# A change to a kernel

A Trainium2 kernel in raw Bass. Each change is traced through the code before it is run; then its result is given, and at the end why.

## The kernel

This version passes the check below. Parts that the changes do not touch are left out, as marked.

~~~python
import math
from contextlib import ExitStack
import concourse.bass as bass
from concourse import mybir
F32 = mybir.dt.float32
BF16 = mybir.dt.bfloat16
F16 = mybir.dt.float16
I32 = mybir.dt.int32
U32 = mybir.dt.uint32
ALU = mybir.AluOpType
ACT = mybir.ActivationFunctionType
AX = mybir.AxisListType.X
ds = bass.ds
N, D, E = 1250, 512, 20000
TP, NT = 125, 10
KC = D // 128
EC = E // TP
# ... lines 18 to 22 left out
class Sig:
    def __init__(self, nc, name):
        self.sem, self.base, self.count = nc.alloc_semaphore(name), 0, 0
    def up(self, k=1):
        self.count += k
        return self.sem, k
# ... lines 29 to 31 left out
    def now(self):
        return self.sem, self.count
# ... lines 34 to 44 left out
    def sb(self, name, shape, dt=F32):
        return self.enter_context(self.nc.sbuf_tensor(f"{name}_{self.k}", shape, dt))
# ... lines 47 to 60 left out
def row(t, i):
# ... lines 62 to 78 left out
class Norm:
# ... lines 80 to 113 left out
    def dve_load(self, k):
# ... lines 115 to 119 left out
        dve.tensor_scalar(self.rows(k), self.g.X[:, k, :], self.mv[:, k, 0:1], self.rs[:, k:k + 1],
                          ALU.subtract, ALU.mult).then_inc(*self.normed.up())
# ... lines 122 to 164 left out
def prepare(g, edges, x, src, dst, edge_attr, W_edge, att_edge, W0, b0):
    nc = g.nc
    dve, pe, pool, sp, act = nc.vector, nc.tensor, nc.gpsimd, nc.sync, nc.scalar
    NW, BATCH = N + 2, 8
    g.X = g.keep("x_res", [TP, NT, D])
    g.ident = g.keep("ident", [128, 128])
# ... lines 171 to 180 left out
    g.posi = edges.enter_context(nc.sbuf_tensor("edge_slots", [TP, EC], I32))
    g.PS = g.ctx.enter_context(nc.psum_tensor("psum", [128, 8, 512], F32))
    with Stage(g) as s:
# ... lines 184 to 192 left out
        ge, oh, cum = early(TP, NT + 1, EC), early(TP, NT, EC), early(TP, NT, EC)
# ... lines 194 to 207 left out
        L = [b[:, 0:BATCH * 128].rearrange("p (c n) -> p c n", n=128) for b in ring]
# ... lines 209 to 212 left out
        bb, di = s.sb("b", [TP, D]), s.sb("dinv", [TP, NT])
# ... lines 214 to 221 left out
        evac, one, mm, kept = s.sig("rows_made"), s.sig("onehots"), s.sig("summed"), s.sig("added")
# ... lines 223 to 226 left out
        sums, taken = s.sig("ct_rows_used"), s.sig("tile_added")
# ... lines 228 to 235 left out
        def sp_program():
# ... lines 237 to 243 left out
            sp.dma_start(bb[:], bcast(b0, TP)).then_inc(*consts.up(16))
# ... lines 245 to 266 left out
        def pool_program():
# ... lines 268 to 288 left out
            pool.tensor_copy(g.identb[:], g.ident[:]).then_inc(*p.up())
# ... lines 290 to 305 left out
        def pe_counts(j):
            u = j % 2
            pe.wait_ge(*target_hot.at(j + 1))
            for w, (a, b) in enumerate(SPANS):
                if j:
                    pe.wait_ge(*kept.at(3 * (j - 1) + w + 1))
# ... lines 312 to 362 left out
        def dve_positions():
# ... lines 364 to 368 left out
            for b in range(NT + 1):
                dve.tensor_scalar(ge[:, b, :], dstf[:], float(TP * b), None, ALU.is_ge).then_inc(*v.up())
            dve.wait_ge(*v.now())
            step(dve.tensor_tensor(oh, ge[:, 0:NT, :], ge[:, 1:NT + 1, :], ALU.subtract))
# ... lines 373 to 376 left out
            dve.tensor_tensor(cnt[:, 1:NT], cum[:, 1:NT, EC - 1], cum[:, 0:NT - 1, EC - 1],
                              ALU.subtract).then_inc(*v.up())
            dve.wait_ge(*v.now())
            dve.nop().then_inc(*counts.up())
            step(dve.tensor_reduce(pos[:], ge[:, 1:NT, :].rearrange("p b c -> p c b"), AX, ALU.add))
            dve.scalar_tensor_tensor(E8[:, :, 1], pos[:], -float(TP), dstf[:], ALU.mult, ALU.add).then_inc(*v.up())
            dve.wait_ge(*p.at(READY))
            dve.wait_ge(*summed.at(1))
            step(dve.tensor_scalar(tot[:], g.PS[0:TP, 5, 0:NT], 1.0, float(BLK - 1), ALU.max, ALU.add))
# ... lines 386 to 389 left out
            step(dve.tensor_tensor(off[:], cblk[:], nblk[:], ALU.subtract))
            step(dve.scalar_tensor_tensor(off[:], off[:], float(BLK), g.PS[0:TP, 4, 0:NT], ALU.mult, ALU.add))
            step(dve.tensor_scalar(off[:], off[:], -1.0, None, ALU.add))
            step(dve.tensor_tensor(off[:, 1:NT], off[:, 1:NT], cum[:, 0:NT - 1, EC - 1], ALU.subtract))
# ... lines 394 to 402 left out
            step(dve.scalar_tensor_tensor(pos[:], lowf[:], float(NB * CH), hif[:], ALU.mult, ALU.add))
            step(dve.tensor_copy(posi[:], pos[:]))
            step(dve.tensor_scalar(dnext[:], E8[:, :, 1], 1.0, None, ALU.add))
        def dve_edge_terms():
            step = Chain(dve, v)
            step(dve.memset(blkb[:], 0.0))
            for b in range(NT - 1):
                step(dve.scalar_tensor_tensor(blkb[:], blkf[:], cblk[:, b:b + 1], blkb[:], ALU.is_ge, ALU.add))
# ... lines 411 to 434 left out
        def dve_counts():
# ... lines 436 to 440 left out
            dve.wait_ge(*kept.at(3 * NB))
            dve.tensor_copy(g.deg[:, 0:1], C[:, 0, N:N + 1]).then_inc(*v.up())
            dve.tensor_tensor(g.deg[:, 1:NT], C[:, 1:NT, N], C[:, 0:NT - 1, N], ALU.subtract).then_inc(*v.up())
            dve.wait_ge(*v.now())
            dve.tensor_scalar(di[:], g.deg[:], 1.0, None, ALU.add).then_inc(*degree.up())
            for n in range(NT - 1, -1, -1):
                if n:
                    step(dve.tensor_tensor(C[:, n, 0:N], C[:, n, 0:N], C[:, n - 1, 0:N], ALU.subtract))
                own = C[:, n, n * TP:(n + 1) * TP]
                dve.tensor_tensor(own, own, g.ident[0:TP, 0:TP], ALU.add).then_inc(*counted.up())
# ... lines 451 to 460 left out
        def dve_place(i):
            u, cols = i % 2, slice(BATCH * i, BATCH * (i + 1))
            if i >= 2:
                dve.wait_ge(*sorted_.at(i - 1))
            dve.tensor_tensor(L[u], g.iota[0:TP, None, 0:128].to_broadcast([TP, BATCH, 128]),
                              lowf[:, cols, None].to_broadcast([TP, BATCH, 128]), ALU.is_equal).then_inc(*placed.up())
# ... lines 467 to 486 left out
        def dve_program():
# ... lines 488 to 494 left out
            for t in range(NT):
                if t in (0, 4, 8, 9):
                    dve.wait_ge(*sums.at({0: 1, 4: 2, 8: 3, 9: 4}[t]))
                dve.scalar_tensor_tensor(y[t % 2], g.PS[0:TP, t % 8, :], di[:, t:t + 1], bb[:], ALU.mult,
# ... lines 499 to 507 left out
        def act_totals(j):
            b = act.value_load(g.blk_tile[0:1, j:j + 1], min_val=0, max_val=NT - 1)
            for w, (x0, x1) in enumerate(SPANS):
                act.wait_ge(*mm.at(3 * j + w + 1))
                act.activation(row(C, b)[:, x0:x1], g.PS[0:TP, TOTAL + w, 0:x1 - x0], ACT.Copy).then_inc(*kept.up())
# ... lines 513 to 541 left out
class Aggregate:
    GROUPS = ((0, 4), (4, 8), (8, NT))
    LOADS = ((0, 0, 5), (0, 5, NT), (1, 0, NT), (2, 0, NT))
    def __init__(self, g, s, H):
        self.g, self.H = g, H
        self.ct = [s.sb(f"ag_ct{i}", [128, NT, (t1 - t0) * TP]) for i, (t0, t1) in enumerate(self.GROUPS)]
        self.loaded = [s.sig(f"counts_loaded{n}") for n in range(len(self.LOADS))]
        self.summed, self.taken = s.sig("ct_rows_used"), s.sig("tile_added")
    def sp_program(self):
        sp, CT = self.g.nc.sync, self.g.CT.rearrange("(k s) d -> s k d", s=128)
        for n, (i, k0, k1) in enumerate(self.LOADS):
            t0, t1 = self.GROUPS[i]
            sp.dma_start(self.ct[i][:, k0:k1, :], CT[:, k0:k1, t0 * TP:t1 * TP]).then_inc(*self.loaded[n].up(16))
    def pe_program(self, row_made):
        pe, g = self.g.nc.tensor, self.g
        for i, (t0, t1) in enumerate(self.GROUPS):
            for k in range(NT):
                if i == 0:
                    pe.wait_ge(*row_made(k))
                for n, load in enumerate(self.LOADS):
                    if load[0:2] == (i, k):
                        pe.wait_ge(*self.loaded[n].at(16))
                for t in range(t0, t1):
# ... lines 565 to 568 left out
                    if i == 2 and k == NT - 1:
                        ins.then_inc(*self.summed.up())
            if i < 2:
                ins.then_inc(*self.summed.up())
    def dve_sums(self, t):
        if t in (0, 4, 8, 9):
            self.g.nc.vector.wait_ge(*self.summed.at({0: 1, 4: 2, 8: 3, 9: 4}[t]))
        return self.g.PS[0:TP, t % 8, :]
class Router:
    def __init__(self, g, s, W_ap, b_ap, ne, **norm):
        self.g, self.s, self.ne, self.W_ap, self.b_ap = g, s, ne, W_ap, b_ap
# ... lines 580 to 585 stand in the diff
        self.chosen, self.listed = s.sig("slots_chosen"), s.sig("slots_turned")
        self.norm = Norm(g, s, **norm)
    def sp_program(self):
        sp = self.g.nc.sync
        sp.dma_start(self.Wt[:], self.W_ap).then_inc(*self.loaded.up(16))
        sp.dma_start(self.bb[:], bcast(self.b_ap, TP)).then_inc(*self.loaded.up(16))
    def pe_products(self, k, u, xT):
        pe, g = self.g.nc.tensor, self.g
        if k >= 2:
            pe.wait_ge(*self.out.at(k - 1))
        elif k == 0:
            pe.wait_ge(*self.loaded.at(32))
        for c in range(KC):
            ins = pe.matmul(g.PS[0:TP, 2 + u, 0:self.ne], xT[:, c, :], self.Wt[:, c, :],
                            start=(c == 0), stop=(c == KC - 1))
        ins.then_inc(*self.norm.used.up())
    def pe_logits(self):
        self.norm.pe_program(self.pe_products)
    def dve_take(self, k, u):
        dve = self.g.nc.vector
# ... lines 606 to 612 stand in the diff
        self.norm.dve_statistics()
        self.norm.dve_program(self.dve_take, beside)
        dve.wait_ge(*self.out.at(NT))
    def act_softmax(self):
        act = self.g.nc.scalar
        act.wait_ge(*self.shifted.at(1))
        act.activation(self.L[:], self.L[:], ACT.Exp).then_inc(*self.exped.up())
    def dve_softmax(self):
        dve, step, L, m = self.g.nc.vector, Chain(self.g.nc.vector, self.v), self.L, self.m
        full = [TP, NT, self.ne]
        step(dve.tensor_reduce(m[:], L[:], AX, ALU.max))
        dve.tensor_tensor(L[:], L[:], m[:, :, None].to_broadcast(full), ALU.subtract).then_inc(*self.shifted.up())
        dve.wait_ge(*self.exped.at(1))
        step(dve.tensor_reduce(m[:], L[:], AX, ALU.add))
        step(dve.reciprocal(m[:], m[:]))
        dve.tensor_tensor(L[:], L[:], m[:, :, None].to_broadcast(full), ALU.mult).then_inc(*self.v.up())
        dve.wait_ge(*self.v.now())
# ... lines 630 to 680 stand in the diff
    VALUES = 6
    def __init__(self, g, s, rt, count, keep, weights_room, places_room):
        self.g, self.rt, self.ne, self.keep_, self.half = g, rt, rt.ne, keep, count // 2
        ne, R = rt.ne, len(self.SHIFTS)
        self.WT = weights_room[:, 0:N].rearrange("p (b n) -> p b n", b=5)
        self.junk = weights_room[:, N:N + N // 2].bitcast(BF16)
        self.same, self.tri = s.sb("same_expert", [128, ne, 16], BF16), s.sb("before_in_tile", [TP, TP], BF16)
        self.ones = s.sb("ones_16", [TP, TP], BF16)
        self.part, self.lane = s.sb("lane_int", [128, 3], I32), s.sb("lane", [128, 5])
        self.steps = s.sb("lane_steps", [128, R], I32)
        self.base, self.next = s.sb("found_bits", [128, 1], I32), s.sb("next_bits", [128, 1], I32)
        self.bits, self.digit = s.sb("threshold", [128, 1], I32), s.sb("digit", [128, 1], I32)
# ... lines 693 to 695 left out
        self.first = s.sb("not_first_tile", [TP, 2 * ne, NT])
        self.tot, self.cum = s.sb("tile_sums", [TP, 2 * ne, NT]), s.sb("sums_before", [TP, 2 * ne, NT])
        self.pos, self.sel = s.sb("place", [TP, ne, NT]), s.sb("has_slot", [TP, ne, NT])
# ... lines 699 to 703 left out
        self.val = s.sb("slot_parts", [TP, NT, ne, self.VALUES], BF16)
        self.vals = s.sb("slot_parts_by_half", [TP, NT, ne, 2, self.VALUES], BF16)
        self.sw = s.sb("slot_w", [self.half, 2, ne])
        self.si, self.sj = s.sb("slot_i", [self.half, 2, ne], I32), s.sb("slot_j", [self.half, 2, ne], I32)
# ... lines 708 to 717 left out
    def dve_constants(self):
        dve, g, ne, step = self.g.nc.vector, self.g, self.ne, Chain(self.g.nc.vector, self.v)
        dve.memset(self.first[:], 1.0).then_inc(*self.v.up())
        dve.tensor_scalar(self.tri[:], g.iota_tp[0:TP, :], g.pcol[0:TP, 0:1], None, ALU.is_gt).then_inc(*self.v.up())
        step(dve.tensor_copy(self.part[:, 0:1], g.pcol[:]))
        dve.memset(self.first[:, :, 0:1], 0.0).then_inc(*self.v.up())
        dve.memset(self.ones[:], 1.0).then_inc(*self.v.up())
        dve.memset(self.base[:], 0).then_inc(*self.v.up())
        dve.tensor_single_scalar(self.part[:, 1:2], self.part[:, 0:1], 15, ALU.bitwise_and).then_inc(*self.v.up())
        step(dve.tensor_single_scalar(self.part[:, 0:1], self.part[:, 0:1], 4, ALU.logical_shift_right))
        dve.tensor_copy(self.lane[:, 0:2], self.part[:, 0:2]).then_inc(*self.v.up())
        step(dve.tensor_single_scalar(self.part[:, 2:3], self.part[:, 1:2], 3, ALU.bitwise_and))
        step(dve.tensor_copy(self.lane[:, 2:3], self.part[:, 2:3]))
        step(dve.tensor_scalar(self.lane[:, 3:4], self.lane[:, 2:3], 0.0, None, ALU.is_equal))
        for r, shift in enumerate(self.SHIFTS[:-1]):
            dve.tensor_scalar(self.steps[:, r:r + 1], self.lane[:, 1:2], float(1 << shift), None,
# ... lines 734 to 738 left out
        for h in range(2):
            dve.tensor_scalar(self.spare[:, h:h + 1], g.pcol[0:self.half, :], float(N + h * self.half), None,
                              ALU.add).then_inc(*self.v.up())
        for t in range(NT):
            dve.memset(self.val[:, t, :, 0:1], float(t)).then_inc(*self.v.up())
        dve.memset(self.val[:, :, :, 2:3], 1.0).then_inc(*self.v.up())
        step(dve.tensor_copy(self.val[:, :, :, 1], g.pcol[0:TP, 0:1, None].to_broadcast([TP, NT, ne])))
    def pe_program(self):
        pe, g, ne, R = self.g.nc.tensor, self.g, self.ne, len(self.SHIFTS)
        for t in range(NT):
            if t % 5 == 0:
                pe.wait_ge(*self.widened[t // 5].at(1))
            ins = pe.transpose(g.PS[:, t // 2, t % 2 * TP:(t % 2 + 1) * TP],
                               self.wide[:, t, :, :].rearrange("p e i -> p (e i)"), g.ident[0:TP, 0:TP])
# ... lines 753 to 759 left out
        pe.transpose(g.PS[0:TP, 6, 0:128], self.base[:].bitcast(F32).to_broadcast([128, TP]),
                     g.ident[:]).then_inc(*self.spread.up())
# ... lines 762 to 775 left out
    def act_program(self):
        act, g = self.g.nc.scalar, self.g
        act.wait_ge(*self.ready.at(1))
        act.activation(self.wide[:, 0:5], self.rt.L[:, 0:5, :, None].to_broadcast([TP, 5, self.ne, 16]),
                       ACT.Copy).then_inc(*self.widened[0].up())
        act.wait_ge(*self.turned.at(1))
        act.activation(self.WT[:, 0:2, :], g.PS[:, 0:2, 0:2 * TP], ACT.Copy).then_inc(*self.part_in.up())
    def dve_search(self):
        dve, g, v, SH = self.g.nc.vector, self.g, self.v, self.SHIFTS
        dve.wait_ge(*self.ready.at(1))
        dve.tensor_copy(self.wide[:, 5:NT], self.rt.L[:, 5:NT, :, None].to_broadcast([TP, 5, self.ne, 16])
                        ).then_inc(*self.widened[1].up())
        dve.wait_ge(*self.turned.at(2))
        dve.tensor_copy(self.WT[:, 2:5, :], g.PS[:, 2:5, 0:2 * TP]).then_inc(*v.up())
# ... lines 790 to 792 left out
        step = Chain(dve, v)
        for r, shift in enumerate(SH):
            last = r == len(SH) - 1
            step(dve.tensor_scalar(self.junk[:], self.WT[:].rearrange("p b n -> p (b n)"), self.bits[:].bitcast(F32),
                                   0.0, ALU.is_ge, ALU.add, accum_out=self.cnt[:]))
            dve.tensor_scalar(self.cond[:], self.cnt[:], float(self.keep_), self.lane[:, 3:4] if last else
                              self.lane[:, 4:5], ALU.is_ge, ALU.max).then_inc(*self.enough.up())
# ... lines 800 to 803 left out
            step(dve.tensor_scalar(self.digit[:], g.PS[:, 5, r:r + 1], -4.0 if last else -1.0,
                                   0.25 if last else float(1 << shift), ALU.add, ALU.mult))
# ... lines 806 to 809 left out
    def dve_parts(self):
        dve, L, step = self.g.nc.vector, self.rt.L, Chain(self.g.nc.vector, self.v)
        step(dve.tensor_copy(self.val[:, :, :, 3], L[:]))
        step(dve.tensor_tensor(self.rest[:], L[:], self.val[:, :, :, 3], ALU.subtract))
        step(dve.tensor_copy(self.val[:, :, :, 4], self.rest[:]))
        step(dve.tensor_tensor(self.rest[:], self.rest[:], self.val[:, :, :, 4], ALU.subtract))
        step(dve.tensor_copy(self.val[:, :, :, 5], self.rest[:]))
    def dve_places(self):
        dve, g, ne, L = self.g.nc.vector, self.g, self.ne, self.rt.L
        step, full, flat = Chain(dve, self.v), [TP, NT, self.ne], "p a b -> p (a b)"
# ... lines 820 to 822 left out
        dve.tensor_tensor(self.marks[:, 0], L[:], T, ALU.is_gt).then_inc(*self.v.up())
        step(dve.tensor_tensor(self.marks[:, 1], L[:], T, ALU.is_equal))
# ... lines 825 to 828 left out
        sums = [g.PS[0:TP, b, 0:2 * NT * ne].rearrange(by_expert, x=2, e=ne) for b in range(2)]
# ... lines 830 to 832 left out
        step(dve.tensor_tensor_scan(self.cum[:].rearrange(flat), self.first[:].rearrange(flat),
                                    self.tot[:].rearrange(flat), 0.0, ALU.mult, ALU.add))
        dve.tensor_scalar(self.need[:], cum[:, 0, :, NT - 1], -1.0, float(self.keep_), ALU.mult,
                          ALU.add).then_inc(*self.v.up())
        step(dve.tensor_tensor(self.tot[:], self.cum[:], self.tot[:], ALU.subtract))
# ... lines 838 to 847 left out
        dve.tensor_scalar(self.high[:, 0], pos, float(self.half) + 0.5, None, ALU.is_lt).then_inc(*self.v.up())
        step(dve.tensor_scalar(self.high[:, 1], pos, float(self.half) + 0.5, None, ALU.is_gt))
        for h in range(2):
            dve.tensor_tensor(self.vals[:, :, :, h, :], self.val[:], self.high[:, h, :, :, None].to_broadcast(
                [TP, NT, ne, self.VALUES]), ALU.mult).then_inc(*self.v.up())
        step(dve.scalar_tensor_tensor(self.pos[:], self.high[:, 1].rearrange("p t e -> p e t"), -float(self.half),
# ... lines 854 to 861 left out
        si, sj, sw = [a[:].rearrange("p h e -> p e h") for a in (self.si, self.sj, self.sw)]
        dve.tensor_scalar(self.sf[:], got[:, :, :, 2], -1.0, 1.0, ALU.mult, ALU.add).then_inc(*self.v.up())
        step(dve.tensor_copy(sw, got[:, :, :, 3]))
        step(dve.tensor_tensor(self.sf[:], self.sf[:], self.spare[:, None, :].to_broadcast([self.half, ne, 2]), ALU.mult))
        dve.tensor_tensor(sw, sw, got[:, :, :, 4], ALU.add).then_inc(*self.v.up())
        step(dve.scalar_tensor_tensor(self.sf[:], got[:, :, :, 0], float(TP), self.sf[:], ALU.mult, ALU.add))
        dve.tensor_tensor(sw, sw, got[:, :, :, 5], ALU.add).then_inc(*self.v.up())
        step(dve.tensor_tensor(sj, self.sf[:], got[:, :, :, 1], ALU.add))
        step(dve.tensor_scalar(si, sj, float(N - 1), None, ALU.min))
class Ranks:
    def __init__(self, s, ne):
        self.ne = ne
        self.cmp, self.low = s.sb("cmp", [TP, NT, ne, ne]), s.sb("low", [TP, ne, ne])
        self.rank, self.rank2 = s.sb("rank", [TP, NT, ne]), s.sb("rank2", [TP, NT, ne])
    def dve_program(self, dve, step, L):
        ne, cmp, low, rank, rank2 = self.ne, self.cmp, self.low, self.rank, self.rank2
# ... lines 878 to 881 left out
        other, own = L[:, :, None, :].to_broadcast(big), L[:, :, :, None].to_broadcast(big)
# ... lines 883 to 889 left out
class FoldAttention:
    def __init__(self, g, s, layers):
        self.g = g
        self.chunks = []
        for layer, (W, att_s, att_d, WA) in enumerate(layers):
# ... lines 895 to 899 left out
        self.att = [[s.sb(f"fold_att{k}{j}", [128, layer[0].shape[1]]) for j in range(2)]
                    for k, layer in enumerate(layers)]
# ... lines 902 to 904 left out
    def sp_vectors(self):
        sp = self.g.nc.sync
        for layer, (W, att_s, att_d, WA) in enumerate(self.layers):
# ... lines 908 to 914 left out
    def dve_chunk(self, n):
# ... lines 916 to 919 left out
        for j in range(2):
            for h in range(4):
                cols = slice(h * wide, (h + 1) * wide)
                if self.folded.count > self.folded.base:
# ... lines 924 to 927 left out
def ffn0(g, gate_w, gate_b, w1, b1, w2, b2, attention_weights):
# ... lines 929 to 932 left out
    SL = -(-CAP // 16) * 16
    HS, Q = SL // 2, HID // 512
    with Stage(g) as s:
# ... lines 936 to 939 left out
        rt = Router(g, s, gate_w.rearrange("(c p) e -> p c e", p=128), gate_b, NE, dram=g.XND)
# ... lines 941 to 943 left out
        xg, wo = [token_room[0:HS, u] for u in range(2)], [row_room[0:HS, u] for u in range(2)]
# ... lines 945 to 948 left out
        biases, kept = s.sig("biases_loaded"), s.sig("x_to_y")
# ... lines 950 to 952 left out
        mm1, mm2, ge = s.sig("up_done"), s.sig("down_done"), s.sig("activated")
# ... lines 954 to 985 left out
        def pool_gather(e):
            if e >= 2:
                pool.wait_ge(*tr.at(e - 1))
            for k in range(2):
                pool.indirect_dma_start(out=xg[e % 2][:, k, :], out_offset=None, in_=g.XND,
                                        in_offset=bass.IndirectOffsetOnAxis(ap=search.si[:, k, e:e + 1], axis=0)
                                        ).then_inc(*gathered[e % 2].up(16))
        def pool_records(c0, c1):
            for c in range(c0, c1):
                pool.indirect_dma_start(out=g.recd, out_offset=bass.IndirectOffsetOnAxis(ap=g.posi[:, c:c + 1], axis=0),
                                        in_=g.E8[:, c, :], in_offset=None).then_inc(*recorded.up(16))
        def pool_program():
# ... lines 998 to 1003 left out
            pool.wait_ge(*kept.at(32))
# ... lines 1005 to 1018 left out
        def pe_up(e, k):
            pe.wait_ge(*ld1[k].at(16 * (e + 1)))
            for m in range(4):
                if k == 0:
                    pe.wait_ge(*tc.at(e + 1))
                else:
                    pe.wait_ge(*ge.at(4 * Q * e + 4 * (k - 1) + m + 1))
# ... lines 1026 to 1029 left out
        def pe_down(e, k):
            pe.wait_ge(*ge.at(4 * Q * e + 4 * (k + 1)))
# ... lines 1032 to 1038 left out
        def pe_program():
            rt.pe_logits()
            pe.wait_ge(*biases.at(32))
            pe.transpose(g.PS[:, 7, 0:128], b1r[:], g.ident[:]).then_inc(*b1s.up())
# ... lines 1043 to 1082 left out
        def act_program():
# ... lines 1084 to 1087 left out
            for e in range(NE):
                for k in range(Q):
                    if Q * e + k >= 2:
                        act.wait_ge(*mm2.at(Q * e + k - 1))
                    for m in range(4):
                        act.wait_ge(*mm1.at(4 * Q * e + 4 * k + m + 1))
                        act.activation(hT[k % 2][:, m, :], g.PS[:, m, 0:SL], ACT.Gelu,
                                       bias=b1T[:, e, 4 * k + m:4 * k + m + 1]).then_inc(*ge.up())
# ... lines 1096 to 1110 left out
        def dve_program():
# ... lines 1112 to 1116 left out
            rank, L = rk.dve_program(dve, step, rt.L), rt.L
# ... lines 1118 to 1120 left out
            dve.tensor_tensor(L[:], L[:], rank[:], ALU.add).then_inc(*search.ready.up())
# ... lines 1122 to 1155 left out
    one, sel = s.sb(f"sel_one_{n}", [3 * n, n]), s.sb(f"sel_{n}", [3 * n, n, TP], BF16)
# ... lines 1157 to 1165 left out
def gnn1(g, W, bias, gamma, beta):
    NH, DH = 4, D // 4
# ... lines 1168 to 1179 left out
def gnn1_tables(g, s, ACC, AM, cst, constants_in, W, bias, gamma, beta, NH, DH):
# ... lines 1181 to 1187 left out
    targets_stored, kept = s.sig("records_loaded"), s.sig("tile_added")
# ... lines 1189 to 1229 left out
    def act_program():
# ... lines 1231 to 1237 left out
        for t in range(NT):
            u = t % 3
            act.wait_ge(*made.at(t + 1))
            if t >= 3:
                act.wait_ge(*stored[u].at(32 * (t // 3)))
                act.wait_ge(*kept.at(t - 2))
            act.activation(by_head(tb[u][:, 0:HW])[:, :, 0:DH], g.PS[0:TP, 2 + u, :].rearrange("p (h c) -> p h c", c=DH),
                           ACT.Copy).then_inc(*heads.up())
    def dve_program():
        step = Chain(dve, v)
# ... lines 1248 to 1253 left out
        for t in range(NT):
# ... lines 1255 to 1263 left out
            dve.tensor_copy(ACC[:, t, :], tb[u][:, 0:HW]).then_inc(*kept.up())
# ... lines 1265 to 1277 left out
def gnn1_blocks(g, s, ACC, AM, NH, DH):
# ... lines 1279 to 1298 left out
    step = Chain(dve, v)
# ... lines 1300 to 1313 left out
    def pool_program():
        for j in range(NB):
# ... lines 1316 to 1319 left out
            for c in range(CH):
                pool.indirect_dma_start(out=hg[j % RING][:, c, :], out_offset=None, in_=g.HT,
                                        in_offset=bass.IndirectOffsetOnAxis(
# ... lines 1323 to 1359 left out
    def dve_alpha(j):
# ... lines 1361 to 1367 left out
        dve.tensor_tensor(al[u][:], al[u][:], look[:, :, 1, :], ALU.subtract).then_inc(*alpha.up())
    def dve_add_sums(j, b):
# ... lines 1370 to 1374 left out
        for h in range(NH):
            cols = slice(h * (DH + 1), (h + 1) * (DH + 1))
# ... lines 1377 to 1384 left out
        tiles = {}
# ... lines 1386 to 1495 left out
        step = Chain(dve, v)
# ... lines 1497 to 1534 left out
def ffn1(g, Wr, br, W1, b1, W2, b2):
    nc = g.nc
    dve, pe, act, sp, pool = nc.vector, nc.tensor, nc.scalar, nc.sync, nc.gpsimd
    NE, F = W1.shape[0], W1.shape[2]
    FC = F // 128
    SB, YR = g.SB, 6
    with Stage(g) as s:
# ... lines 1542 to 1546 left out
        before, cum = s.sb("before", [TP, NE, NT]), s.sb("cum", [TP, NE, NT])
# ... lines 1548 to 1563 left out
        up, up_in, ht, relu = s.sig("up_done"), s.sig("bias_added"), s.sig("turned"), s.sig("activated")
# ... lines 1565 to 1567 left out
        rt = Router(g, s, Wr.rearrange("(c p) e -> p c e", p=128), br, NE, XT=XT, XN=XN)
# ... lines 1569 to 1588 left out
        def pool_program():
# ... lines 1590 to 1599 left out
            for t in range(NT):
                pool.indirect_dma_start(out=g.XS, out_offset=bass.IndirectOffsetOnAxis(ap=posi[:, t:t + 1], axis=0),
                                        in_=XN[:, t, :], in_offset=None).then_inc(*scattered.up(16))
            for u in range(2):
                pool.wait_ge(*stored[u].at(16 * ((SB + 1 - u) // 2)))
            for t in range(NT):
                if t >= YR:
                    pool.wait_ge(*added.at(t - YR + 1))
                pool.indirect_dma_start(out=yt[t % YR][:], out_offset=None, in_=g.YS,
                                        in_offset=bass.IndirectOffsetOnAxis(ap=posi[:, t:t + 1], axis=0)
# ... lines 1610 to 1681 left out
        def dve_places():
            step = Chain(dve, rt.v)
            L = rt.L
# ... lines 1685 to 1688 left out
            dve.tensor_tensor(top[:], top[:], top[:], ALU.subtract).then_inc(*shifted.up())
# ... lines 1690 to 1718 left out
        def dve_up(j):
# ... lines 1720 to 1724 left out
            dve.tensor_tensor(h[u][:], g.PS[:, 2 + u, 0:F], row(b1b, e), ALU.add).then_inc(*up_in.up())
        def dve_down(j):
# ... lines 1727 to 1731 left out
            dve.tensor_tensor(y[u][:], g.PS[:, 6 + u, :], row(b2b, e), ALU.add).then_inc(*down_in.up())
# ... lines 1733 to 1752 left out
def gnn2(g, W1, b1, W2, b2, fcW, fcb):
# ... lines 1754 to 1757 left out
    PS = g.PS
# ... lines 1759 to 1762 left out
    with Stage(g) as s:
# ... lines 1764 to 1766 left out
        ct, psum, RD = [MKF[:, u, :] for u in range(3)], MKF[0:TP, 3, :], MKF[:, 4, :]
# ... lines 1768 to 1779 left out
        mask_in, kept, x_in = s.sig("mask_loaded"), s.sig("x_to_y"), s.sig("y_to_x")
        as_rows, as_copied, as_stored = s.sig("as_rows"), s.sig("as_rows_copied"), s.sig("as_rows_stored")
        as_spread = [s.sig(f"as_row_spread{h}") for h in range(NH)]
        cols, cols_in = s.sig("as_columns"), s.sig("as_columns_copied")
# ... lines 1784 to 1832 left out
        def pool_spread_head(l, h):
# ... lines 1834 to 1839 left out
            for j in range(2):
                row = 8 + 2 * h + j
                pool.dma_start(RR[2 * (h % 2) + j][:], bcast(g.ROWS[row, :], 128)).then_inc(*ab_in[h % 2].up(16))
# ... lines 1843 to 1888 left out
        def pe_columns(l):
# ... lines 1890 to 1892 left out
            ins.then_inc(*cols.up())
        def pe_ab(l, h):
# ... lines 1895 to 1898 left out
            pe.transpose(PS[0:2 * NT, 0, 0:TP], AB[:, h, :, :].rearrange("p j t -> p (j t)"),
                         g.ident[0:TP, 0:TP]).then_inc(*abT.up())
# ... lines 1901 to 1928 left out
        def pe_rden(i):
# ... lines 1930 to 1932 left out
            pe.transpose(PS[0:NT, 6, 0:TP], den[:], g.ident[0:TP, 0:TP]).then_inc(*rdT.up())
# ... lines 1934 to 1980 left out
        def pe_program():
# ... lines 1982 to 1984 left out
            pe.transpose(PS[:, 2, 0:2 * C8], br[:], g.ident[0:2 * C8, 0:2 * C8]).then_inc(*bT.up())
# ... lines 1986 to 2033 left out
        def act_attention(l):
            if l == 0:
                act.wait_ge(*kept.at(32))
                act.wait_ge(*bc_in.at(1))
            first, end = l * HK, (l + 1) * HK
# ... lines 2039 to 2064 left out
        def dve_max(l):
            step = Chain(dve, v)
            dve.wait_ge(*cols.at(l + 1))
# ... lines 2068 to 2115 left out
        def dve_attention(l):
            first, end = l * HK, (l + 1) * HK
# ... lines 2118 to 2155 left out
def ffn2(g, ahead, gfc1, gfc1_b, gfc2, gfc2_b, W1, b1, W2, b2, ln_g, ln_b, tW1, tb1, tW2, tb2, tg, tb):
    nc = g.nc
    dve, pe, act, sp, pool = nc.vector, nc.tensor, nc.scalar, nc.sync, nc.gpsimd
    NE, F = tb1.shape
    FC = F // 128
    GP, UP = 3 * KC, 3 * FC
    full = [TP, NT, D]
    with Stage(g) as s:
# ... lines 2164 to 2168 left out
        t1, t2 = s.sb("t1", [128, NE, KC * F]), s.sb("t2", [128, NE, FC * D])
# ... lines 2170 to 2182 left out
        up, relu = s.sig("up_done"), s.sig("activated")
# ... lines 2184 to 2268 left out
        def act_program():
# ... lines 2270 to 2285 left out
            for i, (t0, t1) in enumerate(groups):
                act.wait_ge(*var.at(i + 1))
                act.activation(rs[:, t0:t1], rs[:, t0:t1], ACT.Sqrt).then_inc(*root.up())
# ... lines 2289 to 2303 left out
        def dve_norm_vectors():
            step = Chain(dve, v)
            dve.wait_ge(*vectors.now())
            dve.tensor_tensor(tl[:], tl[:], l8[:], ALU.subtract).then_inc(*summed.up())
# ... lines 2308 to 2310 left out
        def dve_merge():
# ... lines 2312 to 2317 left out
            dve.tensor_scalar(gd[:], g.ident[0:NE, 0:NE], gc[:, 0:1], None, ALU.mult).then_inc(*gate_ready.up())
# ... lines 2319 to 2322 left out
            for f in range(FC):
                part = slice(f * 128, (f + 1) * 128)
                for e in range(NE):
                    other = t1[:, e, :].rearrange("p (c n) -> p c n", n=F)[:, :, part]
                    step(dve.scalar_tensor_tensor(w1[:, :, part], other, gb[:, e:e + 1], w1[:, :, part], ALU.mult,
# ... lines 2328 to 2333 left out
        def dve_group(i, t0, t1):
            step = Chain(dve, v)
            for t in range(t0, t1):
# ... lines 2337 to 2339 left out
            for t in range(t0, t1):
                dve.bn_aggr(mv[:, t, :], st[:, t, :]).then_inc(*v.up())
            dve.wait_ge(*v.now())
            dve.tensor_scalar(rs[:, t0:t1], mv[:, t0:t1, 1], EPS, None, ALU.add).then_inc(*var.up())
            dve.wait_ge(*root.at(i + 1))
            step(dve.reciprocal(rs[:, t0:t1], rs[:, t0:t1]))
            dve.scalar_tensor_tensor(nb[:, t0:t1], mv[:, t0:t1, 0], -1.0, rs[:, t0:t1], ALU.mult,
                                     ALU.mult).then_inc(*ready.up())
        def dve_finish(i, t0, t1):
            for t in range(t0, t1):
# ... lines 2350 to 2372 left out
def gnn3(g, out, Wt, bias, gamma, beta):
# ... lines 2374 to 2376 left out
    with Stage(g) as s:
        S, H = s.sb("S", full), s.sb("H", full)
# ... lines 2379 to 2384 left out
        done, kept = s.sig("tiles_done"), s.sig("x_to_out")
        norm, ag = Norm(g, s), Aggregate(g, s, H)
        def sp_program():
            sp.dma_start(cst[:, 0, :], bcast(bias, 128)).then_inc(*bias_in.up(16))
            ag.sp_program()
            for k, w in enumerate((gamma, beta)):
                sp.dma_start(cst[:, 1 + k, :], bcast(w, 128)).then_inc(*vectors.up(16))
            rows = out.rearrange("(t p) d -> p t d", p=TP)
            for i, (t0, t1) in enumerate(ag.GROUPS):
                sp.wait_ge(*done.at(i + 1))
                dma_rows(sp, rows[:, t0:t1, :], g.X[:, t0:t1, :], kept)
# ... lines 2396 to 2409 left out
        def act_program():
            norm.act_program()
            for i, (t0, t1) in enumerate(ag.GROUPS):
                act.wait_ge(*var.at(i + 1))
                act.activation(rs[:, t0:t1], rs[:, t0:t1], ACT.Sqrt).then_inc(*root.up())
# ... lines 2415 to 2422 left out
        def dve_group(i, t0, t1):
            step = Chain(dve, v)
            for t in range(t0, t1):
                dve.tensor_tensor(y[:, t - t0, :], ag.dve_sums(t), H[:, t, :], ALU.subtract).then_inc(*ag.taken.up())
            dve.wait_ge(*ag.taken.now())
            for t in range(t0, t1):
# ... lines 2429 to 2431 left out
            for t in range(t0, t1):
                dve.bn_stats(st[:, t, :], S[:, t, :]).then_inc(*v.up())
            dve.wait_ge(*v.now())
            for t in range(t0, t1):
                dve.bn_aggr(mv[:, t, :], st[:, t, :]).then_inc(*v.up())
            dve.wait_ge(*v.now())
            dve.tensor_scalar(rs[:, t0:t1], mv[:, t0:t1, 1], EPS, None, ALU.add).then_inc(*var.up())
            dve.wait_ge(*root.at(i + 1))
            step(dve.reciprocal(rs[:, t0:t1], rs[:, t0:t1]))
            for t in range(t0, t1):
                dve.tensor_scalar(S[:, t, :], S[:, t, :], mv[:, t, 0:1], rs[:, t:t + 1], ALU.subtract,
                                  ALU.mult).then_inc(*v.up())
            dve.wait_ge(*v.now())
            some = [TP, t1 - t0, D]
            if i == 0:
                dve.wait_ge(*vectors.at(32))
            step(dve.tensor_tensor(S[:, t0:t1, :], S[:, t0:t1, :], cst[0:TP, 1:2, :].to_broadcast(some), ALU.mult))
            dve.wait_ge(*beta_in.at(1))
            step(dve.tensor_tensor(g.X[:, t0:t1, :], g.X[:, t0:t1, :], S[:, t0:t1, :], ALU.add))
            dve.nop().then_inc(*done.up())
            for t in range(t0, t1):
                tile_statistics(g, t)
        def dve_program():
# ... lines 2455 to 2465 left out
            for i, (t0, t1) in enumerate(ag.GROUPS):
                dve_group(i, t0, t1)
# ... lines 2468 to 2472 left out
def ffn3(g, out, Wr, br, Wu, bu, Wd, bd):
    nc = g.nc
    dve, pe, act, sp, pool = nc.vector, nc.tensor, nc.scalar, nc.sync, nc.gpsimd
    NE, F = Wd.shape[0], Wd.shape[1]
    NG = Wu.shape[0]
    GS = NE // NG
    K = N // NE
    SL = -(-K // 8) * 8
    FM, FR = -(-F // 128), F % 128
    SG = GS * SL
    rows = [128] * (FM - 1) + [FR]
    with Stage(g) as s:
# ... lines 2485 to 2487 left out
        WDn = [s.sb(f"wd{k}", [128, FM, D]) for k in range(GS)]
        place = [slice(64 * (k % 2), 64 * (k % 2) + SL) for k in range(GS)]
# ... lines 2490 to 2492 left out
        rt = Router(g, s, Wr.rearrange("(c p) e -> p c e", p=128), br, NE, dram=g.XND, by="pool",
                    XN=XN)
        rt.slots(SL, K)
        xg, xgT = XN[0:SL, 0:GS, :], s.sb("xgT", [128, KC, SG])
        hT = XN_all[:, GS:2 * GS, :].rearrange("p a d -> p (a d)")[:, 0:FM * SG].rearrange("p (m n) -> p m n", m=FM)
        wo = g.X[0:SL, 0:2 * GS, :]
        kept, listed, gathered = g.sigs["x_to_out"], s.sig("slots_listed"), s.sig("gathered0")
        lu = [s.sig(f"w1_loaded{u}") for u in range(2)]
        lb, bT, b_in = s.sig("biases_loaded"), s.sig("b1_turned"), s.sig("b1_copied")
        lw = [s.sig(f"w2_loaded{k}") for k in range(GS)]
# ... lines 2503 to 2520 left out
        def sp_program():
# ... lines 2522 to 2525 left out
            for i in range(NG):
# ... lines 2527 to 2530 left out
                for k in range(GS if i + 1 < NG else GS - 2):
                    if i:
                        sp.wait_ge(*md.at(GS // 2 * (i - 1) + k // 2 + 1))
                    sp_down(k, GS * i + k, 0, FM, lw[k])
            sp.wait_ge(*md.at(GS // 2 * (NG - 1)))
            for j, (m0, m1) in enumerate(PARTS):
                for k in (GS - 2, GS - 1):
                    sp_down(k, GS * (NG - 1) + k, m0, m1, last_pair[j])
            sp.wait_ge(*scattered.at(16 * NE))
        def pool_gather(i):
            if i:
                pool.wait_ge(*tr.at(i))
# ... lines 2543 to 2549 stand in the diff
            pool.wait_ge(*listed.at(1))
            for u in range(2):
                pool.wait_ge(*rt.norm.stored[u].now())
            pool_gather(0)
            pool_gather(1)
            pool.wait_ge(*kept.now())
            for i in range(NG):
                if i + 2 < NG:
                    pool_gather(i + 2)
                for k in range(GS):
                    pool_scatter(GS * i + k)
        def pool_scatter(e):
            pool.wait_ge(*ev.at(e + 1))
# ... lines 2563 to 2569 stand in the diff
            if i:
                pe.wait_ge(*sl.at(FM * i))
            else:
                pe.wait_ge(*listed.at(1))
            for c in range(KC):
                for k in range(GS):
                    ins = pe.transpose(g.PS[:, c // 2, (c % 2) * SG + k * SL:(c % 2) * SG + (k + 1) * SL],
                                       xg[:, k, c * 128:(c + 1) * 128], g.ident[0:SL, 0:SL])
            ins.then_inc(*tr.up())
        def pe_up(i):
            pe.wait_ge(*tc.at(i + 1))
            pe.wait_ge(*lu[i % 2].at(16 * (i // 2 + 1)))
# ... lines 2582 to 2588 left out
        def pe_down(i):
            pe.wait_ge(*sl.at(FM * (i + 1)))
            for pair in range(GS // 2):
                ks = (2 * pair, 2 * pair + 1)
                for k in ks:
                    e = GS * i + k
                    if i:
                        pe.wait_ge(*ev.at(e - GS + 1))
                    pe.matmul(g.PS[place[k], 4 + k, :], g.ident[0:NE, e:e + 1].to_broadcast([NE, SL]), bd_rows[:],
                              start=True, stop=False)
                pieces = PARTS if ks[1] == NE - 1 - GS * i else ((0, FM),)
                for j, (m0, m1) in enumerate(pieces):
                    if len(pieces) > 1:
                        pe.wait_ge(*last_pair[j].at(last_pair[j].count - last_pair[j].base))
# ... lines 2603 to 2605 left out
                    for m in range(m0, m1):
                        for k in ks:
                            ins = pe.matmul(g.PS[place[k], 4 + k, :], hT[0:rows[m], m, k * SL:(k + 1) * SL],
                                            WDn[k][0:rows[m], m, :], start=False, stop=(m == FM - 1))
                ins.then_inc(*md.up())
        def pe_program():
            rt.pe_logits()
            pe.wait_ge(*lb.at(48))
            pe.transpose(g.PS[:, 6, 0:NG * (FM - 1)], bur[:], g.ident[0:NG * (FM - 1), 0:NG * (FM - 1)])
            pe.transpose(g.PS[0:FR, 7, 0:NG], bul[:], g.ident[0:NG, 0:NG]).then_inc(*bT.up())
# ... lines 2616 to 2623 left out
        def act_program():
# ... lines 2625 to 2627 left out
            for i in range(NG):
                if i:
                    act.wait_ge(*md.at(GS // 2 * i))
# ... lines 2631 to 2634 left out
        def dve_program():
# ... lines 2636 to 2642 left out
            dve.wait_ge(*kept.now())
# ... lines 2644 to 2648 left out
                dve_rows(i)
        def dve_tokens(i):
            dve.wait_ge(*tr.at(i + 1))
            if i:
                dve.wait_ge(*mu.at(FM * i))
            dve.tensor_copy(xgT[:].rearrange("p (b c) n -> p b (c n)", b=2),
                            g.PS[:, 0:2, 0:2 * SG]).then_inc(*tc.up())
        def dve_rows(i):
            for k in range(GS):
                e = GS * i + k
                row = wo[:, e % (2 * GS), :]
# ... lines 2660 to 2666 stand in the diff
        pe_program()
        act_program()
        dve_program()
def program(nc, A, out):
    with ExitStack() as ctx:
        g = Env(nc, ctx)
        def dram(name, shape, dt=F32):
            return nc.dram_tensor(name, shape, dt, kind="Internal").ap()
        g.recd = dram("recd", (NB * BLK, 8))
        g.XND, g.YP = dram("XND", (N, D)), dram("Y", (N + N // 4, D))
        g.Y = g.YP[0:N, :]
# ... lines 2678 to 2686 left out
        g.blk_tile = g.keep("blk_tile", [1, NB], I32)
        g.srcidx = g.keep("srcidx", [128, NB * CH], I32)
# ... lines 2689 to 2746 left out
~~~

## The check

Each version is built for the chip and then run in the instruction-level simulator with its race detector on. The run must end, and the outputs must be finite and agree with the reference within bounds. A version can fail by a data race, a semaphore race, a deadlock, NaN or inf, wrong values, a read of memory that it has not written, or a refusal by the build. The simulator fills memory that was never written with NaN and refuses most reads of bytes that still belong to an earlier tile. The race detector takes semaphore waits and drains, with what follows from them, as order. Queue order serves between TensorE's matmuls and transposes, except in the row-tile case below; on another engine it does not order a compute instruction's write after an earlier compute instruction's read, whatever the distance. It also counts as data races, when nothing orders them, two engines on one PSUM bank and 32-partition quadrant, reads included; two matmuls from different row tiles of one tiling mode into one bank and quadrant; and two Pool instructions in which different Q7 cores both read or both write the same 16 partitions, the cores being counted from each operand's start partition. A wait on an engine's compute instruction covers its earlier compute instructions. Most reads of SBUF or PSUM bytes last written under another tensor's name are refused, padding included.

## Change 1, to the kernel above

~~~diff
--- before.py
+++ after.py
@@ -580,6 +580,7 @@
         self.Wt, self.bb = s.sb("router_w", [128, KC, ne]), s.sb("router_b", [TP, ne])
         self.L, self.m = s.sb("logits", [TP, NT, ne]), s.sb("sm_m", [TP, NT])
         self.v = s.sig("dve_steps")
+        self.at = list(range(NT))
         self.loaded, self.out = s.sig("router_loaded"), s.sig("logits_out")
         self.shifted, self.exped = s.sig("logits_shifted"), s.sig("logits_exped")
         self.weights, self.turned = s.sig("weights_ready"), s.sig("weights_turned")
@@ -606,7 +607,7 @@
         if k == 0:
             dve.wait_ge(*self.loaded.at(32))
         dve.wait_ge(*self.norm.used.at(k + 1))
-        dve.tensor_tensor(self.L[:, k, :], self.g.PS[0:TP, 2 + u, 0:self.ne], self.bb[:],
+        dve.tensor_tensor(self.L[:, self.at[k], :], self.g.PS[0:TP, 2 + u, 0:self.ne], self.bb[:],
                           ALU.add).then_inc(*self.out.up())
     def dve_logits(self, beside=None):
         dve = self.g.nc.vector
@@ -630,51 +631,58 @@
     def slots(self, count, keep):
         s, ne = self.s, self.ne
         self.count, self.kept = count, keep
-        self.parts = -(-count // 128)
-        self.part = count // self.parts
-        self.WT = s.sb("weights_by_expert", [ne, N])
-        self.ix = s.sb("top_index", [ne, count], U32)
-        self.val, self.idf = s.sb("slot_value", [ne, count]), s.sb("slot_token", [ne, count])
-        self.sw = s.sb("slot_w", [self.part, self.parts, ne])
-        self.si = s.sb("slot_i", [self.part, self.parts, ne], I32)
+        self.at = [2 * (t % (NT // 2)) + t // (NT // 2) for t in range(NT)]
+        self.WT = s.sb("weights_by_expert", [2 * ne, N // 2])[:]
+        self.ix = s.sb("top_index", [2 * ne, count], U32)
+        self.val, self.idf = s.sb("half_value", [2 * ne, count]), s.sb("half_token", [2 * ne, count])
+        self.rval, self.rid = s.sb("turned_value", [2 * ne, count]), s.sb("turned_token", [2 * ne, count])
+        self.ge, self.diff = s.sb("first_half", [count, ne]), s.sb("between_halves", [count, ne])
+        self.sw, self.si = s.sb("slot_w", [count, ne]), s.sb("slot_i", [count, ne], I32)
     def pe_slots(self):
         pe, g, ne = self.g.nc.tensor, self.g, self.ne
         pe.wait_ge(*self.weights.at(1))
-        for t in range(NT):
-            ins = pe.transpose(g.PS[0:ne, t // 4, (t % 4) * TP:(t % 4 + 1) * TP], self.L[:, t, :],
-                               g.ident[0:TP, 0:TP])
+        for j in range(NT // 2):
+            ins = pe.transpose(g.PS[0:2 * ne, j // 4, (j % 4) * TP:(j % 4 + 1) * TP],
+                               self.L[:, 2 * j:2 * j + 2, :].rearrange("p a e -> p (a e)"), g.ident[0:TP, 0:TP])
         ins.then_inc(*self.turned.up())
         pe.wait_ge(*self.chosen.at(1))
-        for k in range(self.parts):
-            cols = slice(k * self.part, (k + 1) * self.part)
-            pe.transpose(g.PS[0:self.part, 0, k * 128:k * 128 + ne], self.val[:, cols], g.ident[0:ne, 0:ne])
-            ins = pe.transpose(g.PS[0:self.part, 1, k * 128:k * 128 + ne], self.idf[:, cols], g.ident[0:ne, 0:ne])
+        for k, (first, second) in enumerate(((self.val, self.rval), (self.idf, self.rid))):
+            pe.transpose(g.PS[0:self.count, k, 0:ne], first[0:ne, :], g.ident[0:ne, 0:ne])
+            ins = pe.transpose(g.PS[0:self.count, k, 128:128 + ne], second[ne:2 * ne, :],
+                               g.ident[ne:2 * ne, ne:2 * ne])
         ins.then_inc(*self.listed.up())
     def dve_slots(self):
         dve, step, g, ne, v = self.g.nc.vector, Chain(self.g.nc.vector, self.v), self.g, self.ne, self.v
-        WT, ix, val, idf = self.WT, self.ix, self.val, self.idf
+        WT, ix, val, idf, n = self.WT, self.ix, self.val, self.idf, self.kept
         dve.nop().then_inc(*self.weights.up())
         dve.wait_ge(*self.turned.at(1))
-        for k in range(3):
-            n = min(4, NT - 4 * k) * TP
-            dve.tensor_copy(WT[:, 4 * k * TP:4 * k * TP + n], g.PS[0:ne, k, 0:n]).then_inc(*v.up())
+        dve.tensor_copy(WT[:, 0:4 * TP], g.PS[0:2 * ne, 0, 0:4 * TP]).then_inc(*v.up())
+        dve.tensor_copy(WT[:, 4 * TP:5 * TP], g.PS[0:2 * ne, 1, 0:TP]).then_inc(*v.up())
         dve.wait_ge(*v.now())
         for i in range(self.count // 8):
             eight = slice(8 * i, 8 * i + 8)
-            step(dve.max(val[:, eight], WT[:]))
-            dve.max_index(ix[:, eight], val[:, eight], WT[:]).then_inc(*v.up())
+            step(dve.max(val[:, eight], WT))
+            dve.max_index(ix[:, eight], val[:, eight], WT).then_inc(*v.up())
             dve.wait_ge(*v.now())
             if i + 1 < self.count // 8:
-                step(dve.match_replace(WT[:], val[:, eight], WT[:], -2.0))
+                step(dve.match_replace(WT, val[:, eight], WT, -2.0))
+        dve.tensor_copy(self.rval[ne:2 * ne, 0:n], val[ne:2 * ne, n - 1::-1]).then_inc(*v.up())
+        dve.tensor_copy(self.rval[ne:2 * ne, n:], val[ne:2 * ne, n:]).then_inc(*v.up())
         step(dve.tensor_copy(idf[:], ix[:]))
-        step(dve.tensor_scalar(val[:], val[:], 0.0, None, ALU.max))
-        if self.kept < self.count:
-            step(dve.memset(val[:, self.kept:self.count], 0.0))
+        dve.tensor_scalar(self.rid[ne:2 * ne, 0:n], idf[ne:2 * ne, n - 1::-1], float(N // 2), None,
+                          ALU.add).then_inc(*v.up())
+        dve.tensor_scalar(self.rid[ne:2 * ne, n:], idf[ne:2 * ne, n:], float(N // 2), None, ALU.add).then_inc(*v.up())
+        dve.wait_ge(*v.now())
         dve.nop().then_inc(*self.chosen.up())
         dve.wait_ge(*self.listed.at(1))
-        for k in range(self.parts):
-            dve.tensor_copy(self.sw[:, k, :], g.PS[0:self.part, 0, k * 128:k * 128 + ne]).then_inc(*v.up())
-            dve.tensor_copy(self.si[:, k, :], g.PS[0:self.part, 1, k * 128:k * 128 + ne]).then_inc(*v.up())
+        (v0, v1), (t0, t1) = [[g.PS[0:self.count, k, 128 * h:128 * h + ne] for h in range(2)] for k in range(2)]
+        dve.tensor_copy(self.sw[:], v1).then_inc(*v.up())
+        step(dve.tensor_copy(self.diff[:], t1))
+        dve.tensor_tensor(self.ge[:], v0, self.sw[:], ALU.is_ge).then_inc(*v.up())
+        step(dve.tensor_tensor(self.diff[:], t0, self.diff[:], ALU.subtract))
+        dve.tensor_tensor(self.sw[:], v0, self.sw[:], ALU.max).then_inc(*v.up())
+        step(dve.tensor_tensor(self.diff[:], self.diff[:], self.ge[:], ALU.mult))
+        dve.tensor_tensor(self.si[:], t1, self.diff[:], ALU.add).then_inc(*v.up())
         dve.wait_ge(*v.now())
 class Search:
     SHIFTS = (26, 22, 18, 14, 10, 6, 2, 0)
@@ -2543,7 +2551,7 @@
             for k in range(GS):
                 e = GS * i + k
                 pool.indirect_dma_start(out=xg[:, k, :], out_offset=None, in_=g.XND,
-                                        in_offset=bass.IndirectOffsetOnAxis(ap=rt.si[:, 0, e:e + 1], axis=0)
+                                        in_offset=bass.IndirectOffsetOnAxis(ap=rt.si[:, e:e + 1], axis=0)
                                         ).then_inc(*gathered.up(16))
         def pool_program():
             rt.norm.store(pool)
@@ -2563,7 +2571,7 @@
             if e:
                 pool.wait_ge(*scattered.at(16 * e))
             pool.indirect_dma_start(out=out, out_offset=bass.IndirectOffsetOnAxis(
-                ap=rt.si[:, 0, e:e + 1], axis=0), in_=wo[:, e % (2 * GS), :], in_offset=None,
+                ap=rt.si[0:K, e:e + 1], axis=0), in_=wo[0:K, e % (2 * GS), :], in_offset=None,
                 compute_op=ALU.add).then_inc(*scattered.up(16))
         def pe_tokens(i):
             pe.wait_ge(*gathered.at(16 * GS * (i + 1)))
@@ -2660,7 +2668,7 @@
                 dve.wait_ge(*md.at(GS // 2 * i + k // 2 + 1))
                 if e >= 2 * GS:
                     dve.wait_ge(*scattered.at(16 * (e - 2 * GS + 1)))
-                dve.tensor_scalar(row, g.PS[place[k], 4 + k, :], rt.sw[:, 0, e:e + 1], None,
+                dve.tensor_scalar(row, g.PS[place[k], 4 + k, :], rt.sw[:, e:e + 1], None,
                                   ALU.mult).then_inc(*ev.up())
         sp_program()
         pool_program()
~~~

### Trace

1. The hunks in order.
- `Router.__init__`: adds `self.at = list(range(NT))`, a Python list.
- `dve_take`: the logits of tile k go to `self.L[:, self.at[k], :]` in place of slot k.
- `slots`: `at` becomes a permutation. `WT` is [2·ne, 625] and `ix`, `val`, `idf` are [2·ne, count]. New buffers are `rval`, `rid`, `ge` and `diff`. `sw` and `si` lose their middle dimension.
- `pe_slots`: five transposes of two tiles each into banks 0 and 1, then four transposes of `val`, `rval`, `idf`, `rid` into banks 0 and 1, columns 0 and 128. Semaphores `turned`, `chosen` and `listed` stay.
- `dve_slots`: two evacuations, the top-8 loop on 2·ne rows, a reversed copy of the second half, and a merge.
- `pool_gather`, `pool_scatter`, `dve_rows`: new indexing of `si` and `sw`; the scatter takes rows 0:K.

2. What is `ne` in ffn3? Its shape comes from `Wd`, whose numbers are not printed, so it has to be bounded. `place` puts SL rows at partition 64, so SL ≤ 64. K = 1250 // NE then gives K ≤ 64, hence NE ≥ 20 (1250 // 19 = 65). `WT` has 2·ne partitions, so NE ≤ 64. A start partition `ne` appears in the new DVE and PE slices, and the row position of a PE operand has to be 0, 32, 64 or 96. That leaves 32 or 64. With 32: K = 39, SL = count = 40. With 64: K = 19, SL = 24. Any other value would put an operand at an illegal start. The numbers below use 32.

3. Does the permutation match the transposes? `at[t] = 2*(t % 5) + t // 5`: t = 0 goes to slot 0, t = 4 to slot 8, t = 5 to slot 1, t = 9 to slot 9. All ten slots are covered once. `self.L[:, 2*j:2*j+2, :]` holds tile j, then tile j+5, so PSUM row e is expert e for tile j, and row 32+e is expert e for tile j+5. Column j·125+p is token j·125+p in the upper rows, and 625 more in the lower rows. `float(N // 2)` is 625. The softmax works within one tile at a time, so the slot order does not touch it. Closed.

4. First transposes and evacuation. j = 0..3 land in bank 0, columns 0 to 499; j = 4 lands in bank 1, columns 0 to 124. The copies read `0:4*TP` of bank 0 and `0:TP` of bank 1, after `turned.at(1)`. These inputs span 125 partitions, one full-height row tile, so PE queue order serves among them, and `ins` is the last. WT columns 0 to 624 are all written before `dve.max`. Closed by `dve.wait_ge(*v.now())`.

5. Top-8 loop. count // 8 = 5 trips, i = 0..4: columns 0:8, 16:24 in the middle, 32:40 at the end. Each `max` is waited by `step`, `max_index` by `v.now()`, and `match_replace` runs for i < 4. All 40 columns of `val` and `ix` are written on 64 rows. All operands start at partition 0. Closed.

6. Reversal. `val[ne:2*ne, n - 1::-1]` with n = 39 walks 38 down to 0, 39 elements into `rval[32:64, 0:39]`; column 39 is copied straight. `step(dve.tensor_copy(idf[:], ix[:]))` precedes the `rid` writes, which read `idf`. `rid` gets the same reversal plus 625. The final wait precedes the increment of `chosen`. Each copy has its input and output in the same quadrant. Rows 0:32 of `rval` and `rid` stay unwritten; `second[ne:2*ne, :]` is the only reader and takes the written rows. Closed.

7. Merge arithmetic. Taking the larger of a[i] and b[38−i] over two descending lists gives the top 39 of the union. Row 39 holds a finite value and a token below 1250; the gather reads it, the scatter stops at K = 39. `diff = t0 − t1`, times the 0/1 `ge`, plus `t1` selects the token. Each `tensor_tensor` has one PSUM input. `sw` is overwritten by the `max` only after the `step` on `diff`, whose wait covers the earlier `ge` read. Closed.

8. Second set of transposes in `pe_slots`, for k = 0:
`pe.transpose(g.PS[0:self.count, k, 0:ne], first[0:ne, :], g.ident[0:ne, 0:ne])`
`ins = pe.transpose(g.PS[0:self.count, k, 128:128 + ne], second[ne:2 * ne, :], g.ident[ne:2 * ne, ne:2 * ne])`
The first reads partitions 0 to 31, the second partitions 32 to 63. The Trainium skill's TensorE page takes the row position from where the SBUF operands start and the column position from the start of the output. So the first occupies row tile 0 and the second row tile 32. Both have 32 contraction rows and 40 output partitions from partition 0: the same tiling mode.

9. Do they share a bank and quadrant? Both write bank k, partitions 0 to 39, hence quadrants 0 and 1 of bank 0. Only the columns differ, 0:32 against 128:160. The skill's PSUM page states that different row tiles must not access one bank at the same time, that software has to order them, and that a collision goes by bank and quadrant, not by address; disjoint columns do not help.

10. Does anything order the pair? The only waits in `pe_slots` are `weights.at(1)` and `chosen.at(1)`, both before the pair. No increment hangs on the first transpose; only the last of the four increments `listed`. PE queue order does not serve across row tiles of one tiling mode in one bank and quadrant. For k = 1 the same pair recurs in bank 1. With ne = 64 the row tiles are 0 and 64 and the result is the same. The removed code read from partition 0 for every transpose, all from one row tile, so it had no such pair. The suspicion holds: an unordered conflict on one PSUM bank.

11. Remaining places. `rt.si[:, e:e + 1]` and `rt.si[0:K, e:e + 1]` have matching data of 40 and 39 rows. `rt.sw[:, e:e + 1]` has 40 rows, as does `row`. The waits on `listed` in `pool_program` and `pe_tokens` are unchanged; where that signal is raised is left out. No further fault shows.

12. Weighing. The arithmetic and DVE ordering hold. The expected failure is the pair of transposes from row tiles 0 and 32 into quadrants 0 and 1 of bank 0, with no wait between; it stands on every schedule. A build refusal is the lesser alternative, should the reversed slice or the start partition be rejected. The forecast is a data race on a PSUM bank.

Verdict before the run: it fails with a data race (chance of passing: 8 in 100).

### Result

The version failed with a data race.

~~~text
PsumBankConflict: PSUM bank conflict (core 0): PE WRITE(psum) and the earlier PE WRITE(psum) both use PSUM bank 0, partitions 0-31, and nothing orders them: the earlier instruction is PE instruction #5937 and engine PE is only synchronized with PE instructions through #5936. PSUM collision: two Tensor Engine matmuls from different row tiles (stationary operands at SBUF partitions 0 and 32, tiling mode 32x128) write the same PSUM bank quadrant (partitions 0-39 and 0-39) without ordering. The PE array runs different row tiles of one tiling mode concurrently; on trn2 this is NRT error 1004 (PSUM_COLLISION) at 4 or more fp32 columns per matmul and silently wrong sums at 1-2 columns.
Prior Instruction I-25262 :  PE Matmult wait:S[slots_chosen]>=3 out=[dt.float32@psum_set:[[4096, 40], [1, 32]]] in=[dt.float32@ident_set:[[128, 32], [1, 32]], dt.float32@half_value_11_set:[[40, 32], [1, 40]]] start_tensor_calc=True stop_tensor_calc=True is_transpose=True tile_size=(32, 64) tile_position=(0, 0) 
Current Instruction I-25263 :  PE Matmult out=[dt.float32@psum_set+128:[[4096, 40], [1, 32]]] in=[dt.float32@ident_set+4128:[[128, 32], [1, 32]], dt.float32@turned_value_11_set+1280:[[40, 32], [1, 40]]] start_tensor_calc=True stop_tensor_calc=True is_transpose=True tile_size=(32, 64) tile_position=(32, 0) 
~~~

## Trying a fix

Steps 8 to 10 found this fault: the message's pair is the `val` transpose at tile position (0, 0) and the `rval` transpose at (32, 0), both in bank 0 of `psum`, partitions 0-39. The `idf` and `rid` pair repeats it in bank 1. Each half needs its own banks.

~~~diff
--- before.py
+++ after.py
@@ -649,5 +649,5 @@
         for k, (first, second) in enumerate(((self.val, self.rval), (self.idf, self.rid))):
             pe.transpose(g.PS[0:self.count, k, 0:ne], first[0:ne, :], g.ident[0:ne, 0:ne])
-            ins = pe.transpose(g.PS[0:self.count, k, 128:128 + ne], second[ne:2 * ne, :],
+            ins = pe.transpose(g.PS[0:self.count, 2 + k, 0:ne], second[ne:2 * ne, :],
                                g.ident[ne:2 * ne, ne:2 * ne])
         ins.then_inc(*self.listed.up())
@@ -676,5 +676,5 @@
         dve.nop().then_inc(*self.chosen.up())
         dve.wait_ge(*self.listed.at(1))
-        (v0, v1), (t0, t1) = [[g.PS[0:self.count, k, 128 * h:128 * h + ne] for h in range(2)] for k in range(2)]
+        (v0, v1), (t0, t1) = [[g.PS[0:self.count, k + 2 * h, 0:ne] for h in range(2)] for k in range(2)]
         dve.tensor_copy(self.sw[:], v1).then_inc(*v.up())
         step(dve.tensor_copy(self.diff[:], t1))
~~~

Row tile 0 now writes only banks 0 and 1, row tile 32 only banks 2 and 3, and `v1` and `t1` follow them. Banks 2 and 3 held the logits, whose DVE reads end before `chosen`. Later PE work on tokens waits for the ffn3 signal `listed`, likely raised after the merge. The remaining risks are a left-out user of banks 2 or 3 and a later fault in the merge that the race hid; both look small. Chance of passing: 87 in 100.

The patched version passed the check.

The run confirms that the pair no longer shares a bank and that no further fault shows in the simulator; the patched version was not run on a chip. The patch cures the fault and gives up no part of the change, only columns of banks 2 and 3. "Each half needs its own banks" is too strong: a semaphore wait between the row tiles would also order them. That ffn3's `listed` comes after the merge remains a guess at left-out lines.

## Why change 1 failed

The rule is in the message and in the Trainium skill's PSUM page: two TensorE writes from different row tiles of one tiling mode must not meet unordered in one bank and quadrant. Before the change every slot transpose started at partition 0, so one row tile served all and queue order was enough. A chip would be harmed too: the skill measured error 1004 at four or more fp32 columns, and each write here has 32.

The trace in hindsight. Steps 8 to 10 decided it, and they hold.

Step 2 holds: the 32-row operands and 40 output partitions in the message agree with its ne = 32 and SL = 40. Step 7 has a slip in one phrase, "Each `tensor_tensor` has one PSUM input": the product of `self.diff` and `self.ge` reads SBUF only. The limit is at most one PSUM input, so nothing follows from the slip.

Step 11 left open where ffn3's `listed` is raised, in left-out lines. The patched version's pass settles the reversed slice and the merge for the simulator.

To carry over. When a change slices a transpose or matmul operand at a new start partition, find its row tile and check that no unordered TensorE write from another row tile of the same tiling mode shares its PSUM bank and quadrant; separate columns are not enough.
